# A change to a kernel

A Trainium2 kernel in raw Bass. Each change is traced through the code before it is run; then its result is given, and at the end why.

## The inputs

From the reference program:

~~~python
kernel_name = 'mk_decoder_preln_d1_seqx_r4_4fdc66'
~~~

The reference program's inputs, by name, type and shape:

~~~text
x: float32 [16, 256, 256]
ctx_1024: float32 [16, 77, 256]
L0_attn_W: float32 [256, 768]
L0_xattn_Wq: float32 [256, 256]
L0_xattn_bq: float32 [256]
L0_xattn_Wk: float32 [256, 256]
L0_xattn_bk: float32 [256]
L0_xattn_Wv: float32 [256, 256]
L0_xattn_bv: float32 [256]
L0_ffn_Wfc_s: float32 [256, 1024]
L0_ffn_bfc_s: float32 [1024]
L0_ffn_Wproj_s: float32 [1024, 256]
L0_ffn_bproj_s: float32 [256]
L0_ffn_Wr: float32 [256, 8]
L0_ffn_Wfc: float32 [8, 256, 1024]
L0_ffn_bfc: float32 [8, 1024]
L0_ffn_Wproj: float32 [8, 1024, 256]
L0_ffn_bproj: float32 [8, 256]
~~~

## The kernel

This version passes the check below. Parts that the changes do not touch are left out, as marked.

~~~python
from contextlib import ExitStack
import concourse.bass as bass
from concourse import mybir
F32 = mybir.dt.float32
F16 = mybir.dt.float16
I32 = mybir.dt.int32
U32 = mybir.dt.uint32
ALU = mybir.AluOpType
ACT = mybir.ActivationFunctionType
AX = mybir.AxisListType
ds = bass.ds
P = 128
LN_EPS = 1e-5
ATTN_EPS = 1e-6
W_SCALE = 256.0
A_SCALE = 16.0
UNSCALE = 1.0 / (W_SCALE * A_SCALE)
LAG = 4
def decoder_layer(nc, x, ctx_in, attn_w, wq_in, bq_in, wk_in, bk_in, wv_in, bv_in,
                  fc_s, bfc_s, proj_s, bproj_s, wr_in, fc, bfc, proj, bproj, out):
    B, S, D = x.shape
    CK = ctx_in.shape[1]
    E, _, H = fc.shape
    T = B * S
    TB = S // P
    TILES = T // P
    DK = D // P
    FC = H // P
    BLK = S
    NSH = T // BLK
    NRT = 2 * T // BLK + E - 1
    NBLK = NSH + NRT
    ROW = D + E + 1
    HALVES = 2 * (E + 1)
    SCALE = float(D) ** -0.5
    assert S == 256 and D == 256 and H == 1024 and CK <= P
    rows_dram = nc.dram_tensor("rows_by_expert", [NRT * BLK, ROW], F32).ap()
    x2_dram = nc.dram_tensor("x2_residual", [T, D], F32).ap()
    def tiles_of(ap, b):
        return ap.rearrange("(b t p) n -> b p t n", t=TB, p=P)[ds(b, 1)].rearrange("b p t n -> p (b t) n")
    out_rows = out.rearrange("b s d -> (b s) d")
    x_rows = x.rearrange("b s d -> (b s) d")
    with ExitStack() as stack:
        def sb(name, shape, dt):
            return stack.enter_context(nc.sbuf_tensor(name, shape, dt))
        def pb(name, shape, dt=F32):
            return stack.enter_context(nc.psum_tensor(name, shape, dt))
        def sem(name):
            return stack.enter_context(nc.semaphore(name))
        w1 = sb("w1_parts", [P, HALVES * 2048], F16)
        w2 = sb("w2_parts", [P, HALVES * 2048], F16)
        rows = sb("rows", [P, TILES, ROW], F32)
        rows16 = rows[:, :, :].bitcast(F16)
# ... lines 54 to 65 left out
        mv = sb("mean_var", [P, 3, TB, 2], F32)
# ... lines 67 to 69 left out
        rstd = sb("rstd", [P, 3 * TB], F32)
        nmax = sb("nmax", [P, TB], F32)
        nbias = sb("nbias", [P, TB], F32)
        psum_p = sb("p_sum", [P, TB], F32)
# ... lines 74 to 76 left out
        lg = sb("logits", [P, TB, E], F32)
        max8 = sb("max8", [P, TB, 8], F32)
        max8_at = sb("max8_at", [P, TB, 8], U32)
        top = sb("top_values", [P, TILES, 2], F32)
        top_f = sb("top_experts", [P, TILES, 2], F32)
        dest = sb("dest_rows", [P, 2, TILES], I32)
        blk_expert = sb("block_expert", [P, NRT], I32)
        FW = ROW * TB + 512 + 1024 + 512 + 1024 + 512 + 256
        fbuf = sb("expert_buffers", [P, FW], F32)
        at = [0]
        def cut(n):
            at[0] += n
            return fbuf[:, at[0] - n:at[0]]
# ... lines 90 to 102 left out
        def lend(n, pattern=None, **dims):
            for r in regions:
                if r[2] - r[1] >= n:
                    r[1] += n
                    ap = r[0][:, r[1] - n:r[1]]
                    return ap.rearrange(pattern, **dims) if pattern else ap
            raise ValueError("no room")
# ... lines 110 to 113 left out
        xn = [lend(TB * D, "p (t n) -> p t n", t=TB) for _ in range(3)]
        xnT = [lend(DK * S, "p (k n) -> p k n", k=DK) for _ in range(3)]
        expk = lend(TB * D, "p (t n) -> p t n", t=TB)
        expq = lend(DK * S, "p (k n) -> p k n", k=DK)
        kfeat = lend(TB * D, "p (t n) -> p t n", t=TB)
        qfeatT = lend(DK * S, "p (k n) -> p k n", k=DK)
        q2T = lend(DK * S, "p (k n) -> p k n", k=DK)
# ... lines 121 to 124 left out
        k2T = lend(DK * CK, "p (k n) -> p k n", k=DK)
        v2 = lend(D)
        bv = lend(D)
        prob = lend(TB * CK, "p (t n) -> p t n", t=TB)
# ... lines 129 to 133 left out
        def scratch(n):
            route[0][1] += n
            return tail2[:, route[0][1] - n:route[0][1]]
        TE = TILES * E
        def te(ap):
            return ap.rearrange("p (t e) -> p t e", e=E)
# ... lines 140 to 167 left out
        bank_kv = pb("bank_kv", [P, 2, 512])
# ... lines 169 to 173 left out
        qps = bank3[:, :].rearrange("p (k n) -> p k n", k=DK)
# ... lines 175 to 177 left out
        v2_ps = bank7[:, 0:D]
        sc_ps = bank7[:, 0:TB * CK].rearrange("p (t n) -> p t n", t=TB)
        pT_ps = bank7[:, 0:S]
        pv_ps = bank_kv[:, 0, :].rearrange("p (t n) -> p t n", t=TB)
        lg_ps = bank_kv[:, 1, 0:TB * E].rearrange("p (t n) -> p t n", t=TB)
# ... lines 183 to 186 left out
        s = {}
        for name in ("const_loaded x_loaded ctx_loaded w1_loaded w2_loaded x2_stored pads_stored "
                     "ident16_set ones_set ident_set pow_set biasT_done bias_ready "
                     "stats_part var_ready rstd_ready xn1_ready xn2_ready xn3_ready "
                     "t1_done t2_done t3_done t1_copied t2_copied t3_copied "
                     "kv_done q_done expk_ready v_copied expq_ready kmin kfeat_ready qmin qfeat_ready "
                     "state_done state_copied attn_done z_step x1_ready "
                     "ctxT_done ctxT_copied k2v2_done k2_ready v2_ready q2_done q2_ready "
                     "scores_done smax_step smax_ready p_ready rinv_ready pT_done pT_copied pv_done x2_ready "
# ... lines 196 to 201 left out
        def live(b):
            return not isinstance(b, int) or 0 <= b < B
        def got(eng, name, b):
            eng.wait_ge(s[name], b + 1)
        def got_if(eng, name, b):
            if isinstance(b, int):
                b = min(b, B - 1)
                if b < 0:
                    return
            eng.wait_ge(s[name], b + 1)
        def apart(eng):
            eng.wait_ge(s["const_loaded"], 10 * 16)
        def steps(eng, step, ahead=1):
            for i in range(-1, LAG + 1):
                step(i)
            with eng.Fori(LAG + 1, B - ahead) as i:
                step(i)
            for i in range(B - ahead, B + LAG):
                step(i)
        def half_of(i):
            if isinstance(i, int) and not LAG <= i < B:
                return 2 * E + i if i in (0, 1) else None
            return i - LAG
        def part_count(i):
            if isinstance(i, int) and not LAG <= i < B:
                return min(max(i, 0), 2)
            return i - (LAG - 2)
# ... lines 229 to 242 left out
        def is_last(G):
            return isinstance(G, int) and G == NBLK - 1
        def next_kind(G, routed):
            if is_last(G):
                return None
            return "routed" if routed or (isinstance(G, int) and G == NSH - 1) else "shared"
        @block.sync
        def _(sp):
            def load(dst, src):
                sp.dma_start(dst, src).then_inc(s["const_loaded"], 16)
# ... lines 253 to 267 left out
            def load_half(half, before):
                shared = isinstance(half, int) and half >= 2 * E
                a = w1_shared[half - 2 * E] if shared else w1_half[ds(half, 1)].rearrange("a p f -> p (a f)")
                c = w2_shared[half - 2 * E] if shared else w2_half[ds(half, 1)].rearrange("a p c n -> p (a c) n")
                sp.wait_ge(s["w_lo"], before)
                sp.dma_start(stage1[:, :], a).then_inc(s["w1_loaded"], 16)
                sp.dma_start(stage2[:, :, :], c).then_inc(s["w2_loaded"], 16)
            def step(i):
                if (half := half_of(i)) is not None:
                    load_half(half, part_count(i))
                b = i + 2
                if (isinstance(b, int) and 1 <= b < B) or not isinstance(b, int):
                    sp.wait_ge(s["x_loaded"], b * 16)
                    sp.dma_start(rows[:, ds(b * TB, TB), 0:D], tiles_of(x_rows, b)).then_inc(s["x_loaded"], 16)
                if live(i - 1):
                    b = i - 1
                    sp.wait_ge(s["ctxT_done"], b)
                    sp.dma_start(ctx_sb[0:CK, :], ctx_in[ds(b, 1)].rearrange("b s d -> s (b d)"))\
                        .then_inc(s["ctx_loaded"], 16)
                if live(i - 3):
                    b = i - 3
                    got(sp, "x2_ready", b)
                    sp.wait_ge(s["x2_stored"], b * 16)
                    sp.dma_start(tiles_of(x2_dram, b), rows[:, ds(b * TB, TB), 0:D])\
                        .then_inc(s["x2_stored"], 16)
            steps(sp, step, ahead=2)
            sp.wait_ge(s["logits_done"], B)
            sp.wait_ge(s["pads_stored"], 16)
            def load_b2(G, e):
                sp.wait_ge(s["y_read"], G)
                src = bproj_s.rearrange("(a n) -> a n", a=1) if isinstance(e, int) else bproj[ds(e, 1)]
                sp.dma_start(b2blk, src.broadcast_to([P, D])).then_inc(s["b2_loaded"], 16)
            def finish_shared(G):
                got(sp, "y_ready", G)
                sp.dma_start(tiles_of(out_rows, G), ybuf).then_inc(s["y_stored"], 16)
            def shared_block(G):
                if isinstance(G, int) and G == 0:
                    sp.wait_ge(s["x2_stored"], B * 16)
                else:
                    sp.wait_ge(s["y_ready"], G)
                sp.dma_start(x2blk, tiles_of(x2_dram, G)).then_inc(s["x2blk_loaded"], 16)
                load_b2(G, E)
                if not (isinstance(G, int) and G == 0):
                    finish_shared(G - 1)
            def last_halves(k):
                for q in range(k, k + 2):
                    load_half(2 * E - 4 + q, B - LAG + 2 + q)
# ... lines 315 to 323 left out
            def load_rows(n):
                sp.wait_ge(s["meta_taken"], n)
                sp.dma_start(xrow, tiles_of(rows_dram, n)).then_inc(s["xrow_loaded"], 16)
            def expert_of(n):
                return sp.value_load(blk_expert[0:1, ds(n, 1)], min_val=0, max_val=E - 1)
# ... lines 329 to 337 left out
        def _(pool):
# ... lines 339 to 353 left out
            pool.tensor_copy(ident16[:, :], ident[:, :]).then_inc(s["ident16_set"], 1)
            def step(k):
                pool.wait_ge(s["var_ready"], k + 1)
                pool.tensor_tensor(rstd[:, :], var_eps[:, :], minus_half[:, :], ALU.pow).then_inc(s["rstd_ready"], 1)
            with pool.Fori(0, B + LAG) as k:
                step(k)
            pool.wait_ge(s["logits_done"], B)
            pool.wait_ge(s["xf_ready"], B)
            pool.iota(iota_i, [[0, TILES], [1, E]], base=0, channel_multiplier=0).then_inc(s["route_iota"], 1)
            pool.iota(iota_blk_i, [[1, NRT]], base=0, channel_multiplier=0).then_inc(s["route_iota"], 1)
# ... lines 364 to 398 left out
        def _(act):
            def copy(dst, src, name):
                act.activation(dst, src, ACT.Copy).then_inc(s[name], 1)
            def convert_hi(half, before):
                act.wait_ge(s["w1_loaded"], (before + 1) * 16)
                act.wait_ge(s["w2_loaded"], (before + 1) * 16)
                act.activation(w1[:, ds(half * 2048, 1024)], stage1[:, :], ACT.Copy, scale=W_SCALE)
                act.activation(w2[:, ds(half * 2048, 1024)], stage2[:, :, :].rearrange("p c n -> p (c n)"),
                               ACT.Copy, scale=W_SCALE).then_inc(s["w_hi"], 1)
            def step(i):
                if live(i - 3):
                    b = i - 3
                    got(act, "smax_ready", b)
                    got_if(act, "pT_done", b - 1)
                    for t in range(TB):
                        op = act.activation(prob[:, t, :], sc_ps[:, t, :], ACT.Exp, bias=nbias[:, t:t + 1],
                                            scale=SCALE, accum_out=psum_p[:, t:t + 1])
                    op.then_inc(s["p_ready"], 1)
                if live(i):
                    got(act, "t1_done", i)
                    copy(xnT[0], tr, "t1_copied")
                if live(i - 1):
                    got(act, "state_done", i - 1)
                    copy(state, bank_st[:, :, 0:D + 1], "state_copied")
                if live(i):
                    got(act, "kv_done", i)
                    got_if(act, "kfeat_ready", i - 1)
                    act.activation(expk, bank_kv[:, :, 0:D], ACT.Exp).then_inc(s["expk_ready"], 1)
                    copy(vones[:, :, 0:D], bank_kv[:, :, D:2 * D], "v_copied")
                    got(act, "q_done", i)
                    got_if(act, "qfeat_ready", i - 1)
                    act.activation(expq, qps, ACT.Exp).then_inc(s["expq_ready"], 1)
                if live(i - 3):
                    got(act, "pT_done", i - 3)
                    got_if(act, "pv_done", i - 4)
                    copy(probT[0:CK, :], pT_ps[0:CK, :], "pT_copied")
                if live(i - 2):
                    got(act, "t2_done", i - 2)
                    copy(xnT[1], tr, "t2_copied")
                    got(act, "ctxT_done", i - 2)
                    copy(ctxT, ctxT_ps, "ctxT_copied")
                if live(i - 4):
                    got(act, "t3_done", i - 4)
                    copy(xnT[2], tr, "t3_copied")
                if live(i - 2):
                    got(act, "k2v2_done", i - 2)
                    for m in range(DK):
                        op = act.activation(k2T[:, m, :], k2T_ps[:, m, :], ACT.Identity, bias=bk[:, m:m + 1])
                    op.then_inc(s["k2_ready"], 1)
                    got(act, "q2_done", i - 2)
                    for m in range(DK):
                        op = act.activation(q2T[:, m, :], q2ps[:, m, :], ACT.Identity, bias=bq[:, m:m + 1])
                    op.then_inc(s["q2_ready"], 1)
                if (half := half_of(i)) is not None:
                    convert_hi(half, part_count(i))
            act.wait_ge(s["biasT_done"], 1)
            copy(bias_cols[:, :], q2ps.rearrange("p k n -> p (k n)")[:, 0:NB1 + 2 * DK], "bias_ready")
            act.wait_ge(s["bias_ready"], 1)
            steps(act, step)
            act.wait_ge(s["route_step"], 1)
            act.activation(edlog, dlog, ACT.Exp).then_inc(s["exp_gate"], 1)
            def body(G, parity, routed, before):
                e = E
                if routed:
                    e = act.value_load(blk_expert[0:1, ds(G - NSH, 1)], min_val=0, max_val=E - 1)
                for f in range(FC):
                    got(act, "up_done", FC * G + f)
                    if not (isinstance(G, int) and FC * G + f < 2):
                        act.wait_ge(s["g_ready"], FC * G + (f - 1))
                    bias = bias_cols[:, ds(e * FC + f, 1)]
                    act.activation(g32[f % 2], hid[f % 2][:, 0:BLK], ACT.Gelu_apprx_tanh, bias=bias,
                                   scale=UNSCALE).then_inc(s["gelu_done"], 1)
                    if f == 5 and not is_last(G):
                        got(act, "rowT_done", G + 1)
                        copy(xT[1 - parity].rearrange("p k l n -> p (k l n)"), rowT_ps, "xT_ready")
                    if isinstance(G, int) and G in (0, NSH - 1) and f in (2, 6):
                        q = 2 * (G > 0) + (f == 6)
                        act.wait_ge(s["routed"], 1)
                        convert_hi(2 * E - 4 + q, B - LAG + 2 + q)
# ... lines 478 to 482 left out
        def _(dve):
            route_count = [0]
            def chain(op, name, count, own=False):
                op.then_inc(s[name], 1)
                if own:
                    apart(dve)
                dve.wait_ge(s[name], count)
            def convert_lo(half, before):
                dve.wait_ge(s["w_hi"], before + 1)
                for w, stage in ((w1, stage1[:, :]), (w2, stage2[:, :, :].rearrange("p c n -> p (c n)"))):
                    op = dve.scalar_tensor_tensor(w[:, ds(half * 2048 + 1024, 1024)], stage, W_SCALE,
                                                  w[:, ds(half * 2048, 1024)], ALU.mult, ALU.subtract)
                op.then_inc(s["w_lo"], 1)
            def step(i):
                if live(i - 3):
                    b = i - 3
                    got(dve, "scores_done", b)
                    got_if(dve, "p_ready", b - 1)
                    chain(dve.reduce_max(nmax[:, :], sc_ps, AX.X, negate=True), "smax_step", b + 1)
                    dve.tensor_scalar(nbias[:, :], nmax[:, :], SCALE, None, ALU.mult).then_inc(s["smax_ready"], 1)
                if live(i):
                    got(dve, "expk_ready", i)
                    chain(dve.tensor_scalar(expk, expk, 1.0, None, ALU.min), "kmin", i + 1)
                    got(dve, "v_copied", i)
                    got_if(dve, "state_done", i - 1)
                    dve.scalar_tensor_tensor(kfeat, bank_kv[:, :, 0:D], 1.0, expk, ALU.add, ALU.max)\
                        .then_inc(s["kfeat_ready"], 1)
                if live(i - 3):
                    got(dve, "p_ready", i - 3)
                    dve.reciprocal(rinv[:, :], psum_p[:, :]).then_inc(s["rinv_ready"], 1)
                if live(i - 1):
# ... lines 514 to 518 left out
                    for t in range(TB):
                        r = rows[:, ds(b * TB + t, 1), 0:D].rearrange("p a n -> p (a n)")
                        op = dve.scalar_tensor_tensor(r, bank_st[:, t, 0:D], zinv[:, t:t + 1], r, ALU.mult, ALU.add)
                    op.then_inc(s["x1_ready"], 1)
                if live(i):
                    got(dve, "expq_ready", i)
                    chain(dve.tensor_scalar(expq, expq, 1.0, None, ALU.min), "qmin", i + 1)
                    dve.scalar_tensor_tensor(qfeatT, qps, 1.0, expq, ALU.add, ALU.max).then_inc(s["qfeat_ready"], 1)
                if live(i - 3):
                    b = i - 3
                    got(dve, "rinv_ready", b)
                    got(dve, "pv_done", b)
                    for t in range(TB):
                        r = rows[:, ds(b * TB + t, 1), 0:D].rearrange("p a n -> p (a n)")
                        op = dve.scalar_tensor_tensor(r, pv_ps[:, t, :], rinv[:, t:t + 1], r, ALU.mult, ALU.add)
                    op.then_inc(s["x2_ready"], 1)
                if live(i - 2):
                    b = i - 2
                    got(dve, "k2_ready", b)
                    dve.tensor_tensor(v2[0:CK, :], v2_ps[0:CK, :], bv[0:CK, :], ALU.add).then_inc(s["v2_ready"], 1)
                norms = [(0, i + 1), (1, i - 1), (2, i - 3)]
                norms = [(n, b) for n, b in norms if live(b)]
                if norms:
                    k = i + 1
                    for n, b in norms:
                        apart(dve)
                        if n == 0:
# ... lines 546 to 548 left out
                        for t in range(TB):
                            r = rows[:, ds(b * TB + t, 1), 0:D].rearrange("p a n -> p (a n)")
                            op = dve.bn_stats(stats[:, n, t, :], r)
                    chain(op, "stats_part", 2 * k + 1, own=True)
                    for n, b in norms:
                        for t in range(TB):
                            op = dve.bn_aggr(mv[:, n, t, :], stats[:, n, t, :])
                    chain(op, "stats_part", 2 * k + 2)
                    dve.tensor_scalar(var_eps[:, :].rearrange("p (n t) -> p n t", n=3), mv[:, :, :, 1], LN_EPS, None,
                                      ALU.add).then_inc(s["var_ready"], 1)
                if live(i - 4):
                    b = i - 4
                    got(dve, "logits_done", b)
                    chain(dve.tensor_copy(lg[:, :, :], lg_ps), "logits_copied", b + 1, own=True)
                    for t in range(TB):
                        op = dve.max(max8[:, t, :], lg[:, t, :])
                    chain(op, "max_step", b + 1, own=True)
                    for t in range(TB):
                        op = dve.max_index(max8_at[:, t, :], max8[:, t, :], lg[:, t, :])
                    chain(op, "top_step", b + 1)
                    dve.tensor_copy(top[:, ds(b * TB, TB), :], max8[:, :, 0:2])
                    dve.tensor_copy(top_f[:, ds(b * TB, TB), :], max8_at[:, :, 0:2]).then_inc(s["top_ready"], 1)
                    dve.wait_ge(s["x2_stored"], (b + 1) * 16)
                    hi = rows16[:, ds(b * TB, TB), 0:D]
                    lo = rows16[:, ds(b * TB, TB), D:2 * D]
                    chain(dve.tensor_scalar(hi, xn[2], A_SCALE, None, ALU.mult), "hi_step", b + 1)
                    dve.scalar_tensor_tensor(lo, xn[2], A_SCALE, hi, ALU.mult, ALU.subtract).then_inc(s["xf_ready"], 1)
                if norms:
                    dve.wait_ge(s["rstd_ready"], k + 1)
                    for n, b in norms:
                        got_if(dve, f"t{n + 1}_done", b - 1)
                        if n == 2:
                            got_if(dve, "xf_ready", b - 1)
                        for t in range(TB):
                            r = rows[:, ds(b * TB + t, 1), 0:D].rearrange("p a n -> p (a n)")
                            op = dve.tensor_scalar(xn[n][:, t, :], r, mv[:, n, t, 0:1],
                                                   rstd[:, n * TB + t:n * TB + t + 1], ALU.subtract, ALU.mult)
                        op.then_inc(s[f"xn{n + 1}_ready"], 1)
                if (half := half_of(i)) is not None:
                    convert_lo(half, part_count(i))
            dve.memset(mv[:, :, :, :], 1.0)
            dve.memset(vones[:, :, D:D + 1], 1.0)
            dve.memset(ones16[:, :], 1.0).then_inc(s["ones_set"], 1)
            dve.wait_ge(s["ones_set"], 1)
            dve.wait_ge(s["const_loaded"], 10 * 16)
            steps(dve, step)
            def then(op):
                route_count[0] += 1
                chain(op, "route_step", route_count[0])
            def over_e(ap):
                return ap.rearrange("p (t a) -> p t a", a=1).broadcast_to([P, TILES, E])
            dve.wait_ge(s["top_ready"], B)
            dve.wait_ge(s["w_lo"], 2 + B - LAG)
            then(dve.tensor_tensor(dlog, top[:, :, 1], top[:, :, 0], ALU.subtract))
# ... lines 603 to 660 left out
            def body(G, parity, routed, before):
                for f in range(FC):
                    c = FC * G + f
                    got(dve, "gelu_done", c)
                    if not (isinstance(c, int) and c < 4):
                        dve.wait_ge(s["down_done"], c - 3)
                    g = gs[f % 4]
                    chain(dve.tensor_scalar(g[:, 0, :], g32[f % 2], A_SCALE, None, ALU.mult), "g_hi", c + 1)
                    dve.scalar_tensor_tensor(g[:, 1, :], g32[f % 2], A_SCALE, g[:, 0, :], ALU.mult, ALU.subtract)\
                        .then_inc(s["g_ready"], 1)
                    if f == 2 and not (isinstance(G, int) and G == 0):
                        evacuate(G - 1, 1 - parity, shared=before == "shared")
                    if f == 6 and next_kind(G, routed) == "routed":
                        n = G + (1 - NSH)
                        expert = dve.value_load(blk_expert[0:1, ds(n, 1)], min_val=0, max_val=E - 1)
                        got(dve, "rowT_done", G + 1)
                        if not (isinstance(n, int) and n < 2):
                            dve.wait_ge(s["y_added"], (n - 1) * (16 * TB))
                        dve.tensor_copy(gate[1 - parity][:, :],
                                        xrow[:, :, ds(expert + D, 1)].rearrange("p t a -> p (t a)"))
                        dve.tensor_copy(token[1 - parity][:, :], xrow[:, :, ROW - 1].bitcast(I32))\
                            .then_inc(s["meta_taken"], 1)
                    if isinstance(G, int) and G in (0, NSH - 1) and f in (2, 6):
                        q = 2 * (G > 0) + (f == 6)
                        convert_lo(2 * E - 4 + q, B - LAG + 2 + q)
# ... lines 686 to 689 left out
        def _(pe):
            def tile(t):
                return slice(t * P, (t + 1) * P)
            def transpose_norm(n):
                for t in range(TB):
                    for k in range(DK):
                        op = pe.transpose(tr[:, k, tile(t)], xn[n][:, t, tile(k)], ident[:, :])
                return op
            def step(i):
                if live(i - 3):
                    b = i - 3
                    got(pe, "q2_ready", b)
                    got(pe, "v2_ready", b)
                    for t in range(TB):
                        for m in range(DK):
                            op = pe.matmul(sc_ps[:, t, :], q2T[:, m, tile(t)], k2T[:, m, :], start=m == 0, stop=m == DK - 1)
                    op.then_inc(s["scores_done"], 1)
                if live(i):
                    got(pe, "xn1_ready", i)
                    got_if(pe, "t3_copied", i - 5)
                    transpose_norm(0).then_inc(s["t1_done"], 1)
                if live(i - 1):
                    b = i - 1
                    got(pe, "kfeat_ready", b)
                    got_if(pe, "x1_ready", b - 1)
                    for m in range(DK):
                        for t in range(TB):
                            op = pe.matmul(bank_st[:, m, 0:D + 1], kfeat[:, t, tile(m)], vones[:, t, :],
                                           start=t == 0, stop=t == TB - 1)
                    op.then_inc(s["state_done"], 1)
                if live(i):
                    got(pe, "t1_copied", i)
                    got_if(pe, "x2_ready", i - 4)
                    got_if(pe, "logits_copied", i - 5)
                    for t in range(TB):
                        for k in range(DK):
                            op = pe.matmul(bank_kv[:, t, :], xnT[0][:, k, tile(t)], wqkv[:, k, D:3 * D],
                                           start=k == 0, stop=k == DK - 1)
                    op.then_inc(s["kv_done"], 1)
                    got_if(pe, "qfeat_ready", i - 1)
                    for m in range(DK):
                        for k in range(DK):
                            op = pe.matmul(qps[:, m, :], wqkv[:, k, tile(m)], xnT[0][:, k, :],
                                           start=k == 0, stop=k == DK - 1)
                    op.then_inc(s["q_done"], 1)
                if live(i - 3):
                    got(pe, "p_ready", i - 3)
# ... lines 737 to 759 left out
                if live(i - 3):
                    b = i - 3
                    got(pe, "pT_copied", b)
                    got_if(pe, "kfeat_ready", i)
                    for t in range(TB):
                        op = pe.matmul(pv_ps[:, t, :], probT[0:CK, tile(t)], v2[0:CK, :], start=True, stop=True)
                    op.then_inc(s["pv_done"], 1)
# ... lines 767 to 784 left out
                    op.then_inc(s["q2_done"], 1)
                if live(i - 4):
                    got(pe, "t3_copied", i - 4)
                    got_if(pe, "kfeat_ready", i)
                    for t in range(TB):
                        for k in range(DK):
                            op = pe.matmul(lg_ps[:, t, :], xnT[2][:, k, tile(t)], wr[:, k, :], start=k == 0, stop=k == DK - 1)
                    op.then_inc(s["logits_done"], 1)
            pe.wait_ge(s["const_loaded"], 10 * 16)
            pe.wait_ge(s["ident_set"], 2)
            pe.wait_ge(s["ident16_set"], 1)
            pe.wait_ge(s["ones_set"], 1)
            n = NB1 + 2 * DK
            pe.transpose(bank6[:, 0:n], bias_rows[0:n, :], ident[0:n, 0:n]).then_inc(s["biasT_done"], 1)
            pe.wait_ge(s["bias_ready"], 1)
            steps(pe, step)
            def transpose_rows(source):
                for k in range(DK):
                    for part in range(2):
                        for t in range(TB):
                            at = ((k * 2 + part) * TB + t) * P
                            op = pe.transpose(rowT_ps[:, at:at + P], source(t, part, k), ident16[:, :])
                op.then_inc(s["rowT_done"], 1)
            def shared_source(G):
                def source(t, part, k):
                    at = part * D + k * P
                    return rows16[:, ds(G * TB + t, 1), at:at + P].rearrange("p a n -> p (a n)")
                return source
            xrow16 = xrow.bitcast(F16)
            def routed_source(t, part, k):
                at = part * D + k * P
                return xrow16[:, t, at:at + P]
            def up(G, parity, e, f):
                c = FC * G + f
                if not (isinstance(c, int) and c < 2):
                    pe.wait_ge(s["gelu_done"], c - 1)
                x = xT[parity]
                for k in range(DK):
                    w_hi, w_lo = (w1[:, ds(e * 4096 + (k * 2048 + part * 1024 + f * P), P)] for part in range(2))
                    pe.matmul(hid[f % 2][:, 0:BLK], w_hi, x[:, k, 0, :], start=k == 0, stop=False)
                    pe.matmul(hid[f % 2][:, 0:BLK], w_hi, x[:, k, 1, :], start=False, stop=False)
                    op = pe.matmul(hid[f % 2][:, 0:BLK], w_lo, x[:, k, 0, :], start=False, stop=k == DK - 1)
                op.then_inc(s["up_done"], 1)
# ... lines 828 to 840 left out
            def body(G, parity, routed, before):
                def expert_of(n):
                    return pe.value_load(blk_expert[0:1, ds(n, 1)], min_val=0, max_val=E - 1)
                if isinstance(G, int) and G == NSH:
                    pe.wait_ge(s["routed"], 1)
                e = expert_of(G - NSH) if routed else E
                e_before = expert_of(G - (NSH + 1)) if before == "routed" else E
                for f in range(FC):
                    if f == 0:
                        got(pe, "xT_ready", G)
                    up(G, parity, e, f)
                    if f >= 2:
                        down(G, parity, e, f - 2)
                    elif before is not None:
                        down(G - 1, 1 - parity, e_before, FC - 2 + f)
                    if f == 4 and not is_last(G):
                        if next_kind(G, routed) == "routed":
                            pe.wait_ge(s["xrow_loaded"], 16 * (G + (2 - NSH)))
                            transpose_rows(routed_source)
                        else:
                            transpose_rows(shared_source(G + 1))
                if is_last(G):
                    for f in range(FC - 2, FC):
                        down(G, parity, e, f)
# ... lines 865 to 876 left out
_INS = ['x', 'ctx_1024', 'L0_attn_W', 'L0_xattn_Wq', 'L0_xattn_bq', 'L0_xattn_Wk', 'L0_xattn_bk', 'L0_xattn_Wv',
        'L0_xattn_bv', 'L0_ffn_Wfc_s', 'L0_ffn_bfc_s', 'L0_ffn_Wproj_s', 'L0_ffn_bproj_s', 'L0_ffn_Wr',
        'L0_ffn_Wfc', 'L0_ffn_bfc', 'L0_ffn_Wproj', 'L0_ffn_bproj']
def kernel(**inputs):
# ... lines 881 to 885 left out
    for name in _INS:
        a = np.ascontiguousarray(inputs[name])
        arrays["in_" + name] = a
        args.append(nc.dram_tensor("in_" + name, a.shape, mybir.dt.from_np(a.dtype), kind="ExternalInput").ap())
    out = nc.dram_tensor("out", inputs["x"].shape, F32, kind="ExternalOutput").ap()
# ... lines 891 to 894 left out
~~~

## The check

Each version is built for the chip and then run in the instruction-level simulator with its race detector on. The run must end, and the outputs must be finite and agree with the reference within bounds. A version can fail by a data race, a semaphore race, a deadlock, NaN or inf, wrong values, a read of memory that it has not written, or a refusal by the build. The simulator fills memory that was never written with NaN and refuses most reads of bytes that still belong to an earlier tile.

## Change 1, to the kernel above

~~~diff
--- before.py
+++ after.py
@@ -187,9 +187,9 @@
         s = {}
         for name in ("const_loaded x_loaded ctx_loaded w1_loaded w2_loaded x2_stored pads_stored "
                      "ident16_set ones_set ident_set pow_set biasT_done bias_ready "
-                     "stats_part var_ready rstd_ready xn1_ready xn2_ready xn3_ready "
+                     "sums_step stats_step var_ready rstd_ready xn1_ready xn2_ready xn3_ready "
                      "t1_done t2_done t3_done t1_copied t2_copied t3_copied "
-                     "kv_done q_done expk_ready v_copied expq_ready kmin kfeat_ready qmin qfeat_ready "
+                     "kv_done q_done expk_ready v_copied expq_ready reluk_ready reluq_ready kfeat_ready qfeat_ready "
                      "state_done state_copied attn_done z_step x1_ready "
                      "ctxT_done ctxT_copied k2v2_done k2_ready v2_ready q2_done q2_ready "
                      "scores_done smax_step smax_ready p_ready rinv_ready pT_done pT_copied pv_done x2_ready "
@@ -211,12 +211,12 @@
             eng.wait_ge(s[name], b + 1)
         def apart(eng):
             eng.wait_ge(s["const_loaded"], 10 * 16)
-        def steps(eng, step, ahead=1):
-            for i in range(-1, LAG + 1):
+        def steps(eng, step, first, end):
+            for i in range(-2, first):
                 step(i)
-            with eng.Fori(LAG + 1, B - ahead) as i:
+            with eng.Fori(first, end) as i:
                 step(i)
-            for i in range(B - ahead, B + LAG):
+            for i in range(end, B + LAG + 1):
                 step(i)
         def half_of(i):
             if isinstance(i, int) and not LAG <= i < B:
@@ -275,7 +275,7 @@
             def step(i):
                 if (half := half_of(i)) is not None:
                     load_half(half, part_count(i))
-                b = i + 2
+                b = i + 3
                 if (isinstance(b, int) and 1 <= b < B) or not isinstance(b, int):
                     sp.wait_ge(s["x_loaded"], b * 16)
                     sp.dma_start(rows[:, ds(b * TB, TB), 0:D], tiles_of(x_rows, b)).then_inc(s["x_loaded"], 16)
@@ -290,7 +290,7 @@
                     sp.wait_ge(s["x2_stored"], b * 16)
                     sp.dma_start(tiles_of(x2_dram, b), rows[:, ds(b * TB, TB), 0:D])\
                         .then_inc(s["x2_stored"], 16)
-            steps(sp, step, ahead=2)
+            steps(sp, step, LAG, B - 3)
             sp.wait_ge(s["logits_done"], B)
             sp.wait_ge(s["pads_stored"], 16)
             def load_b2(G, e):
@@ -355,7 +355,7 @@
             def step(k):
                 pool.wait_ge(s["var_ready"], k + 1)
                 pool.tensor_tensor(rstd[:, :], var_eps[:, :], minus_half[:, :], ALU.pow).then_inc(s["rstd_ready"], 1)
-            with pool.Fori(0, B + LAG) as k:
+            with pool.Fori(0, B + LAG + 1) as k:
                 step(k)
             pool.wait_ge(s["logits_done"], B)
             pool.wait_ge(s["xf_ready"], B)
@@ -406,24 +406,28 @@
                 act.activation(w2[:, ds(half * 2048, 1024)], stage2[:, :, :].rearrange("p c n -> p (c n)"),
                                ACT.Copy, scale=W_SCALE).then_inc(s["w_hi"], 1)
             def step(i):
-                if live(i - 3):
-                    b = i - 3
-                    got(act, "smax_ready", b)
-                    got_if(act, "pT_done", b - 1)
-                    for t in range(TB):
-                        op = act.activation(prob[:, t, :], sc_ps[:, t, :], ACT.Exp, bias=nbias[:, t:t + 1],
-                                            scale=SCALE, accum_out=psum_p[:, t:t + 1])
-                    op.then_inc(s["p_ready"], 1)
                 if live(i):
                     got(act, "t1_done", i)
                     copy(xnT[0], tr, "t1_copied")
                 if live(i - 1):
                     got(act, "state_done", i - 1)
                     copy(state, bank_st[:, :, 0:D + 1], "state_copied")
+                if live(i - 3):
+                    b = i - 3
+                    got(act, "smax_ready", b)
+                    got_if(act, "pT_done", b - 1)
+                    for t in range(TB):
+                        op = act.activation(prob[:, t, :], sc_ps[:, t, :], ACT.Exp, bias=nbias[:, t:t + 1],
+                                            scale=SCALE, accum_out=psum_p[:, t:t + 1])
+                    op.then_inc(s["p_ready"], 1)
+                if (half := half_of(i)) is not None:
+                    convert_hi(half, part_count(i))
                 if live(i):
                     got(act, "kv_done", i)
                     got_if(act, "kfeat_ready", i - 1)
                     act.activation(expk, bank_kv[:, :, 0:D], ACT.Exp).then_inc(s["expk_ready"], 1)
+                    got_if(act, "state_done", i - 1)
+                    act.activation(kfeat, bank_kv[:, :, 0:D], ACT.Relu).then_inc(s["reluk_ready"], 1)
                     copy(vones[:, :, 0:D], bank_kv[:, :, D:2 * D], "v_copied")
                     got(act, "q_done", i)
                     got_if(act, "qfeat_ready", i - 1)
@@ -435,6 +439,10 @@
                 if live(i - 2):
                     got(act, "t2_done", i - 2)
                     copy(xnT[1], tr, "t2_copied")
+                if live(i):
+                    got_if(act, "attn_done", i - 1)
+                    act.activation(qfeatT, qps, ACT.Relu).then_inc(s["reluq_ready"], 1)
+                if live(i - 2):
                     got(act, "ctxT_done", i - 2)
                     copy(ctxT, ctxT_ps, "ctxT_copied")
                 if live(i - 4):
@@ -449,12 +457,10 @@
                     for m in range(DK):
                         op = act.activation(q2T[:, m, :], q2ps[:, m, :], ACT.Identity, bias=bq[:, m:m + 1])
                     op.then_inc(s["q2_ready"], 1)
-                if (half := half_of(i)) is not None:
-                    convert_hi(half, part_count(i))
             act.wait_ge(s["biasT_done"], 1)
             copy(bias_cols[:, :], q2ps.rearrange("p k n -> p (k n)")[:, 0:NB1 + 2 * DK], "bias_ready")
             act.wait_ge(s["bias_ready"], 1)
-            steps(act, step)
+            steps(act, step, LAG + 1, B)
             act.wait_ge(s["route_step"], 1)
             act.activation(edlog, dlog, ACT.Exp).then_inc(s["exp_gate"], 1)
             def body(G, parity, routed, before):
@@ -493,20 +499,55 @@
                     op = dve.scalar_tensor_tensor(w[:, ds(half * 2048 + 1024, 1024)], stage, W_SCALE,
                                                   w[:, ds(half * 2048, 1024)], ALU.mult, ALU.subtract)
                 op.then_inc(s["w_lo"], 1)
+            def layer_norm(n, b):
+                got_if(dve, f"t{n + 1}_done", b - 1)
+                if n == 2:
+                    got_if(dve, "xf_ready", b - 1)
+                for t in range(TB):
+                    r = rows[:, ds(b * TB + t, 1), 0:D].rearrange("p a n -> p (a n)")
+                    op = dve.tensor_scalar(xn[n][:, t, :], r, mv[:, n, t, 0:1],
+                                           rstd[:, n * TB + t:n * TB + t + 1], ALU.subtract, ALU.mult)
+                op.then_inc(s[f"xn{n + 1}_ready"], 1)
             def step(i):
+                if live(i - 5):
+                    got(dve, "logits_done", i - 5)
+                    dve.tensor_copy(lg[:, :, :], lg_ps).then_inc(s["logits_copied"], 1)
+                if live(i + 1) or live(i - 2) or live(i - 4):
+                    dve.wait_ge(s["rstd_ready"], i + 2)
+                for n, b in ((1, i - 2), (2, i - 4), (0, i + 1)):
+                    if live(b):
+                        layer_norm(n, b)
                 if live(i - 3):
                     b = i - 3
                     got(dve, "scores_done", b)
                     got_if(dve, "p_ready", b - 1)
                     chain(dve.reduce_max(nmax[:, :], sc_ps, AX.X, negate=True), "smax_step", b + 1)
                     dve.tensor_scalar(nbias[:, :], nmax[:, :], SCALE, None, ALU.mult).then_inc(s["smax_ready"], 1)
+                if live(i - 4):
+                    b = i - 4
+                    dve.wait_ge(s["x2_stored"], (b + 1) * 16)
+                    got(dve, "xn3_ready", b)
+                    hi = rows16[:, ds(b * TB, TB), 0:D]
+                    lo = rows16[:, ds(b * TB, TB), D:2 * D]
+                    chain(dve.tensor_scalar(hi, xn[2], A_SCALE, None, ALU.mult), "hi_step", b + 1)
+                    dve.scalar_tensor_tensor(lo, xn[2], A_SCALE, hi, ALU.mult, ALU.subtract).then_inc(s["xf_ready"], 1)
+                if live(i - 5):
+                    b = i - 5
+                    apart(dve)
+                    got(dve, "logits_copied", b)
+                    for t in range(TB):
+                        op = dve.max(max8[:, t, :], lg[:, t, :])
+                    chain(op, "max_step", b + 1, own=True)
+                    for t in range(TB):
+                        op = dve.max_index(max8_at[:, t, :], max8[:, t, :], lg[:, t, :])
+                    chain(op, "top_step", b + 1)
+                    dve.tensor_copy(top[:, ds(b * TB, TB), :], max8[:, :, 0:2])
+                    dve.tensor_copy(top_f[:, ds(b * TB, TB), :], max8_at[:, :, 0:2]).then_inc(s["top_ready"], 1)
+                if (half := half_of(i)) is not None:
+                    convert_lo(half, part_count(i))
                 if live(i):
-                    got(dve, "expk_ready", i)
-                    chain(dve.tensor_scalar(expk, expk, 1.0, None, ALU.min), "kmin", i + 1)
-                    got(dve, "v_copied", i)
-                    got_if(dve, "state_done", i - 1)
-                    dve.scalar_tensor_tensor(kfeat, bank_kv[:, :, 0:D], 1.0, expk, ALU.add, ALU.max)\
-                        .then_inc(s["kfeat_ready"], 1)
+                    got(dve, "reluk_ready", i)
+                    dve.scalar_tensor_tensor(kfeat, expk, 1.0, kfeat, ALU.min, ALU.add).then_inc(s["kfeat_ready"], 1)
                 if live(i - 3):
                     got(dve, "p_ready", i - 3)
                     dve.reciprocal(rinv[:, :], psum_p[:, :]).then_inc(s["rinv_ready"], 1)
@@ -521,9 +562,8 @@
                         op = dve.scalar_tensor_tensor(r, bank_st[:, t, 0:D], zinv[:, t:t + 1], r, ALU.mult, ALU.add)
                     op.then_inc(s["x1_ready"], 1)
                 if live(i):
-                    got(dve, "expq_ready", i)
-                    chain(dve.tensor_scalar(expq, expq, 1.0, None, ALU.min), "qmin", i + 1)
-                    dve.scalar_tensor_tensor(qfeatT, qps, 1.0, expq, ALU.add, ALU.max).then_inc(s["qfeat_ready"], 1)
+                    got(dve, "reluq_ready", i)
+                    dve.scalar_tensor_tensor(qfeatT, expq, 1.0, qfeatT, ALU.min, ALU.add).then_inc(s["qfeat_ready"], 1)
                 if live(i - 3):
                     b = i - 3
                     got(dve, "rinv_ready", b)
@@ -532,14 +572,8 @@
                         r = rows[:, ds(b * TB + t, 1), 0:D].rearrange("p a n -> p (a n)")
                         op = dve.scalar_tensor_tensor(r, pv_ps[:, t, :], rinv[:, t:t + 1], r, ALU.mult, ALU.add)
                     op.then_inc(s["x2_ready"], 1)
-                if live(i - 2):
-                    b = i - 2
-                    got(dve, "k2_ready", b)
-                    dve.tensor_tensor(v2[0:CK, :], v2_ps[0:CK, :], bv[0:CK, :], ALU.add).then_inc(s["v2_ready"], 1)
-                norms = [(0, i + 1), (1, i - 1), (2, i - 3)]
-                norms = [(n, b) for n, b in norms if live(b)]
+                norms = [(n, b) for n, b in ((0, i + 2), (1, i - 1), (2, i - 3)) if live(b)]
                 if norms:
-                    k = i + 1
                     for n, b in norms:
                         apart(dve)
                         if n == 0:
@@ -549,49 +583,23 @@
                         for t in range(TB):
                             r = rows[:, ds(b * TB + t, 1), 0:D].rearrange("p a n -> p (a n)")
                             op = dve.bn_stats(stats[:, n, t, :], r)
-                    chain(op, "stats_part", 2 * k + 1, own=True)
+                    chain(op, "sums_step", i + 3, own=True)
                     for n, b in norms:
                         for t in range(TB):
                             op = dve.bn_aggr(mv[:, n, t, :], stats[:, n, t, :])
-                    chain(op, "stats_part", 2 * k + 2)
+                    chain(op, "stats_step", i + 3)
                     dve.tensor_scalar(var_eps[:, :].rearrange("p (n t) -> p n t", n=3), mv[:, :, :, 1], LN_EPS, None,
                                       ALU.add).then_inc(s["var_ready"], 1)
-                if live(i - 4):
-                    b = i - 4
-                    got(dve, "logits_done", b)
-                    chain(dve.tensor_copy(lg[:, :, :], lg_ps), "logits_copied", b + 1, own=True)
-                    for t in range(TB):
-                        op = dve.max(max8[:, t, :], lg[:, t, :])
-                    chain(op, "max_step", b + 1, own=True)
-                    for t in range(TB):
-                        op = dve.max_index(max8_at[:, t, :], max8[:, t, :], lg[:, t, :])
-                    chain(op, "top_step", b + 1)
-                    dve.tensor_copy(top[:, ds(b * TB, TB), :], max8[:, :, 0:2])
-                    dve.tensor_copy(top_f[:, ds(b * TB, TB), :], max8_at[:, :, 0:2]).then_inc(s["top_ready"], 1)
-                    dve.wait_ge(s["x2_stored"], (b + 1) * 16)
-                    hi = rows16[:, ds(b * TB, TB), 0:D]
-                    lo = rows16[:, ds(b * TB, TB), D:2 * D]
-                    chain(dve.tensor_scalar(hi, xn[2], A_SCALE, None, ALU.mult), "hi_step", b + 1)
-                    dve.scalar_tensor_tensor(lo, xn[2], A_SCALE, hi, ALU.mult, ALU.subtract).then_inc(s["xf_ready"], 1)
-                if norms:
-                    dve.wait_ge(s["rstd_ready"], k + 1)
-                    for n, b in norms:
-                        got_if(dve, f"t{n + 1}_done", b - 1)
-                        if n == 2:
-                            got_if(dve, "xf_ready", b - 1)
-                        for t in range(TB):
-                            r = rows[:, ds(b * TB + t, 1), 0:D].rearrange("p a n -> p (a n)")
-                            op = dve.tensor_scalar(xn[n][:, t, :], r, mv[:, n, t, 0:1],
-                                                   rstd[:, n * TB + t:n * TB + t + 1], ALU.subtract, ALU.mult)
-                        op.then_inc(s[f"xn{n + 1}_ready"], 1)
-                if (half := half_of(i)) is not None:
-                    convert_lo(half, part_count(i))
+                if live(i - 2):
+                    b = i - 2
+                    got(dve, "k2_ready", b)
+                    dve.tensor_tensor(v2[0:CK, :], v2_ps[0:CK, :], bv[0:CK, :], ALU.add).then_inc(s["v2_ready"], 1)
             dve.memset(mv[:, :, :, :], 1.0)
             dve.memset(vones[:, :, D:D + 1], 1.0)
             dve.memset(ones16[:, :], 1.0).then_inc(s["ones_set"], 1)
             dve.wait_ge(s["ones_set"], 1)
             dve.wait_ge(s["const_loaded"], 10 * 16)
-            steps(dve, step)
+            steps(dve, step, LAG + 2, B - 2)
             def then(op):
                 route_count[0] += 1
                 chain(op, "route_step", route_count[0])
@@ -696,14 +704,6 @@
                         op = pe.transpose(tr[:, k, tile(t)], xn[n][:, t, tile(k)], ident[:, :])
                 return op
             def step(i):
-                if live(i - 3):
-                    b = i - 3
-                    got(pe, "q2_ready", b)
-                    got(pe, "v2_ready", b)
-                    for t in range(TB):
-                        for m in range(DK):
-                            op = pe.matmul(sc_ps[:, t, :], q2T[:, m, tile(t)], k2T[:, m, :], start=m == 0, stop=m == DK - 1)
-                    op.then_inc(s["scores_done"], 1)
                 if live(i):
                     got(pe, "xn1_ready", i)
                     got_if(pe, "t3_copied", i - 5)
@@ -717,6 +717,14 @@
                             op = pe.matmul(bank_st[:, m, 0:D + 1], kfeat[:, t, tile(m)], vones[:, t, :],
                                            start=t == 0, stop=t == TB - 1)
                     op.then_inc(s["state_done"], 1)
+                if live(i - 3):
+                    b = i - 3
+                    got(pe, "q2_ready", b)
+                    got(pe, "v2_ready", b)
+                    for t in range(TB):
+                        for m in range(DK):
+                            op = pe.matmul(sc_ps[:, t, :], q2T[:, m, tile(t)], k2T[:, m, :], start=m == 0, stop=m == DK - 1)
+                    op.then_inc(s["scores_done"], 1)
                 if live(i):
                     got(pe, "t1_copied", i)
                     got_if(pe, "x2_ready", i - 4)
@@ -726,7 +734,7 @@
                             op = pe.matmul(bank_kv[:, t, :], xnT[0][:, k, tile(t)], wqkv[:, k, D:3 * D],
                                            start=k == 0, stop=k == DK - 1)
                     op.then_inc(s["kv_done"], 1)
-                    got_if(pe, "qfeat_ready", i - 1)
+                    got_if(pe, "reluq_ready", i - 1)
                     for m in range(DK):
                         for k in range(DK):
                             op = pe.matmul(qps[:, m, :], wqkv[:, k, tile(m)], xnT[0][:, k, :],
@@ -760,7 +768,7 @@
                 if live(i - 3):
                     b = i - 3
                     got(pe, "pT_copied", b)
-                    got_if(pe, "kfeat_ready", i)
+                    got_if(pe, "v_copied", i)
                     for t in range(TB):
                         op = pe.matmul(pv_ps[:, t, :], probT[0:CK, tile(t)], v2[0:CK, :], start=True, stop=True)
                     op.then_inc(s["pv_done"], 1)
@@ -785,7 +793,7 @@
                     op.then_inc(s["q2_done"], 1)
                 if live(i - 4):
                     got(pe, "t3_copied", i - 4)
-                    got_if(pe, "kfeat_ready", i)
+                    got_if(pe, "v_copied", i)
                     for t in range(TB):
                         for k in range(DK):
                             op = pe.matmul(lg_ps[:, t, :], xnT[2][:, k, tile(t)], wr[:, k, :], start=k == 0, stop=k == DK - 1)
@@ -797,7 +805,7 @@
             n = NB1 + 2 * DK
             pe.transpose(bank6[:, 0:n], bias_rows[0:n, :], ident[0:n, 0:n]).then_inc(s["biasT_done"], 1)
             pe.wait_ge(s["bias_ready"], 1)
-            steps(pe, step)
+            steps(pe, step, LAG + 1, B)
             def transpose_rows(source):
                 for k in range(DK):
                     for part in range(2):
~~~

### Trace

1. Hunks in order.
 - Names: `stats_part`, `kmin`, `qmin` go; `sums_step`, `stats_step`, `reluk_ready`, `reluq_ready` come.
 - `steps` takes `first, end`, runs i from -2 to B+LAG.
 - SP: x load is `b = i + 3`, loop LAG to B-3.
 - Pool: B+LAG+1 trips on `rstd`.
 - ACT: Exp on `sc_ps` moves after `state_copied`; `convert_hi` moves up; Relu into `kfeat` and `qfeatT` is new.
 - DVE: `layer_norm` runs one step after its statistics; `logits_copied` work runs at i-5; `convert_lo` moves up; `kfeat` and `qfeatT` are `min` plus `add` over SBUF; the `v_copied` and `state_done` waits leave; the `v2` add moves last.
 - PE: scores move after the state product; the `qps` guard becomes `reluq_ready`; the `pv_ps` and `lg_ps` guards become `v_copied`.

2. Statistics counts. `norms` is non-empty for i=-2 (block 0) through i=B+2 (`live(i - 3)`), B+5 trips. Pool has B+LAG+1 = B+5. After step i `var_ready` is i+3, and the next step waits for `rstd_ready` at (i+1)+2. At i=-1: one rstd, wait 1. At i=B+3: wait B+5. Slots match too: statistics for (0,i+2), (1,i-1), (2,i-3) become (0,j+1), (1,j-2), (2,j-4) at j=i+1. The counts agree.

3. Does `bn_aggr` overwrite `mv` while the norm reads it? `chain(op, "sums_step", i + 3, own=True)` waits for a DVE instruction later than those reads. `rstd` is rewritten only after `var_ready`, later still. Closed.

4. Loop edges. The DVE loop covers 6 to B-3, so block i+2 stays below B and i-5 is at least 1. SP covers 4 to B-4, so i+3 is at most B-1; i=-2 loads block 1. PE and ACT cover 5 to B-1 and then B to B+4, with dead blocks skipped by `live`. Weight halves: `half_of` gives 0 at i=4 with part count 2, after i=0 and 1, in order on every engine. No index leaves its range.

5. Could moving `convert_hi` and `convert_lo` up deadlock? ACT at step i first needs `t1_done` i, `state_done` i-1, `smax_ready` i-3. PE gives the first two from `xn1_ready` i and `kfeat_ready` i-1 of DVE step i-1. Scores need `q2_ready` and `v2_ready` of i-3, both from step i-1. DVE issues `smax_ready` before `convert_lo`, and its `layer_norm(0, i+1)` needs `t1_done` i besides `rstd_ready` i+2. SP's half load for i follows its x2 store of step i-1, which needs DVE step i-1. No cycle appears in the printed lines.

6. `rows16` hi/lo writes over the fp32 rows of i-4. Are the readers finished? `x2_stored` at (b+1)*16 covers the store, and `got(dve, "xn3_ready", b)` covers the norm's read and the fresh `xn[2]`. `xn[2]` is next rewritten after `xf_ready` and `t3_done`. These waits cover it.

7. Feature arithmetic: relu(x) + min(exp(x), 1) equals max(x + 1, min(exp(x), 1)) on both signs. ACT reads PSUM and writes SBUF fp32, which is legal. ACT Exp precedes Relu; the Trainium skill states ScalarE is strict FIFO, so `reluk_ready` also follows the write of `expk`. The in-place add reads `kfeat` after Relu completed. The values are right.

8. WAR on those buffers. Relu into `kfeat` waits `got_if(act, "state_done", i - 1)`, so PE has read the old block. The same wait protects the following write of `vones`. Relu into `qfeatT` waits `attn_done` i-1. Both are guarded.

9. `bank_kv`. DVE no longer reads K from it, so the readers of K and V are Exp, Relu and the v copy, the last giving `v_copied`. `pv_ps` and `lg_ps` wait for it. For kv(1), `t1_copied` 1 follows ACT's v copy of block 0. `qps` is rewritten after `reluq_ready` i-1, which follows Exp. The bank is safe.

10. Now the waits that left the K feature block: `got(dve, "v_copied", i)` and `got_if(dve, "state_done", i - 1)`. The second moved to ACT. Where did the first go? It used to make `kfeat_ready` imply that `vones[:, :, 0:D]` was written. The reader is PE's state product, `pe.matmul(bank_st[:, m, 0:D + 1], kfeat[:, t, tile(m)], vones[:, t, :], ...)`, which waits only `kfeat_ready` b and `x1_ready` b-1. ACT now issues Relu, `reluk_ready`, and only then the copy into `vones`. DVE starts its add on `reluk_ready`, while that copy runs.

11. Does another wait order block 0? At PE step 1, before the state product, stand `xn1_ready` 1 (DVE step 0, before `kfeat`), no `t3_copied` wait (index -4), `kfeat_ready` 0, and no `x1_ready` wait (index -1). In step 0 the printed PE waits are `xn1_ready` 0 and `t1_copied` 0, both earlier than the copy; the `v_copied` guards sit under `live(i - 3)` and `live(i - 4)` and are absent. Part of PE `step` is left out; its printed neighbours are the i-3 and i-2 blocks, and the diff adds nothing there. DVE learns of a post-copy event only at `reluq_ready` 0, after it has raised `kfeat_ready` 0. No path exists.

12. Later blocks. Block 1 at PE step 2: attention of block 0 can bring in `qfeat_ready` 0, which covers only the copy of block 0, so block 1 looks open as well. A middle block, say 5 at PE step 6: PE step 5 had `got_if(pe, "v_copied", i)` with i=5 before the pv product, so it is ordered. The hole is at the start of the pipeline.

13. Can it bite? For block 0 the DVE add over 512 fp32 elements and the ACT copy of 512 elements start about together, after the same Relu. PE may find the copy finished, but nothing makes it so. If it came early it would read never-written V values, which the check counts as a failure too. The race detector needs only the missing order.

14. Remaining places. `v2` is rewritten after `got(dve, "pv_done", b)` of the older block in the same step, and PE reads it at the next step after `v2_ready`. `lg` is rewritten after the previous `top_step`. `bank7` scores follow `q2_ready` and `v2_ready`, and ACT's `pT_copied` of i-4 precedes `q2_ready` of i-3. One semaphore more in net is a small growth.

15. Weighing: one fault stands, the unordered ACT write and PE read of `vones` for block 0 (and likely 1). The missing order holds on every schedule, whereas such a read needs unlucky timing. The forecast is a data race on SBUF reported at the first state product.

Verdict before the run: it fails with a data race (chance of passing: 6 in 100).

### Result

The version failed with a data race.

~~~text
RaceCondition: Single-core race (core 0)
READ(expert_buffers) without proper synchronization with prior op WRITE(expert_buffers) which is Activation instruction #7, but this READ is only synchronized with Activation instructions through #6.
Prior Instruction I-610 : ACT Activation out=[dt.float32@expert_buffers_set+512:[[4370, 128], [257, 2], [1, 256]]] in=[dt.float32@bank_kv_set+256:[[1024, 128], [512, 2], [1, 256]], 0, 1, 0] func=ActivationFunctionType.Copy  update:S[v_copied]++1
Current Instruction I-3314 :  PE Matmult wait:S[kfeat_ready]>=1 out=[dt.float32@bank_st_set:[[1024, 128], [1, 257]]] in=[dt.float32@expert_buffers_set+512:[[4370, 128], [1, 257]], dt.float32@w2_parts_set+15360:[[18432, 128], [1, 128]]] start_tensor_calc=True stop_tensor_calc=False tile_size=(128, 128) tile_position=(0, 0) 
~~~

## Trying a fix

Step 10 found it. Activation #7, I-610, is block 0's V copy into `vones`, raising `v_copied`; #6 is the Relu raising `reluk_ready`. PE's I-3314 reads `vones` after only `kfeat_ready` >= 1. PE must wait for `v_copied` b; this keeps DVE's new early start.

~~~diff
--- before.py
+++ after.py
@@ -712,4 +712,5 @@
                     b = i - 1
                     got(pe, "kfeat_ready", b)
+                    got(pe, "v_copied", b)
                     got_if(pe, "x1_ready", b - 1)
                     for m in range(DK):
~~~

The added wait orders every state product after its own block's V copy, for blocks 0 and 1 as well as later ones. No deadlock appears: that copy needs `kv_done` b and `state_done` b-1, both earlier on PE. Only ACT raises `v_copied`, in order, so its counts stay sound. The change is large and parts are left out; a second race hidden behind this one, likely in a shared bank or buffer, is the main risk. Chance of passing: 85 in 100.

The patched version passed the check.

The run confirms that the added order satisfies the check; the patched version was not run on a chip. The patch cures the fault. DVE's add can still overlap ACT's V copy; only PE's state product gives up its start before that copy ends. From block 3 on, `got_if(pe, "v_copied", i)` under `live(i - 3)` already gave this order.

## Why change 1 failed

The rule comes from the code and the message: a wait covers ACT only through the instruction that raised the semaphore waited for, so `reluk_ready`, and `kfeat_ready` after it, cannot vouch for the later copy. The Trainium skill's architecture overview agrees that engines run in parallel and synchronize only through semaphores.

Before the change, `got(dve, "v_copied", i)` stood ahead of the DVE write of `kfeat` and supplied this order. A chip has nothing more to order the pair.

The trace in hindsight. The forecast of a data race at the first state product was right. Steps 10 and 11 decided it, and they hold: the dropped `v_copied` wait and the walk through PE's waits for block 0. Step 11 rested partly on left-out lines of PE `step`; the message settles block 0. Step 12's claim about block 1 stays unproved, since only block 0 is reported, and the repair covers every block. Step 13's read of never-written values was not seen. No second fault showed: the patched version passes with the other moved waits as the change left them, though no run tested them one by one.

To carry over. When a change moves work from one engine to another and drops a wait there, list every buffer whose readiness the old semaphore implied for its waiters. Then trace the first blocks, where guards under `live(i - 3)` do not yet run.
